# A change to a kernel

A Trainium2 kernel in raw Bass. Each change is traced through the code before it is run; then its result is given, and at the end why.

## The inputs

From the reference program:

~~~python
kernel_name = 'mk_decoder_postln_d1_seqx_r4_2c579a'
~~~

The reference program's inputs, by name, type and shape:

~~~text
x: float32 [8, 512, 256]
ctx_1024: float32 [8, 1024, 256]
L0_attn_Wq: float32 [1024, 256]
L0_attn_Wk: float32 [1024, 256]
L0_attn_Wv: float32 [256, 256]
L0_attn_Wdl: float32 [192, 256]
L0_attn_Wdt: float32 [16, 256]
L0_attn_Wout: float32 [256, 256]
L0_attn_A_log: float32 [16]
L0_attn_dt_bias: float32 [16]
L0_attn_Lp: float32 [16, 12]
L0_attn_ln_g: float32 [256]
L0_attn_ln_b: float32 [256]
L0_xattn_Wq: float32 [256, 256]
L0_xattn_Wk: float32 [256, 256]
L0_xattn_Wv: float32 [256, 256]
L0_xattn_Wo: float32 [256, 256]
L0_xattn_bo: float32 [256]
L0_ffn_gate_w: float32 [32, 256]
L0_ffn_gate_b: float32 [32]
L0_ffn_w1: float32 [32, 257, 1024]
L0_ffn_w2: float32 [32, 1025, 256]
~~~

## The kernel

This version passes the check below. Parts that the changes do not touch are left out, as marked.

~~~python
from contextlib import ExitStack
import numpy as np
import concourse.bass as bass
from concourse import mybir
F32 = mybir.dt.float32
BF16 = mybir.dt.bfloat16
ALU = mybir.AluOpType
ACT = mybir.ActivationFunctionType
AX_X = mybir.AxisListType.X
P = 128
B, T, D = 8, 512, 256
H, S, HD = 16, 64, 16
LV, LEVELS = 12, 10
KV = 1024
E, F = 32, 1024
G = T // P
KD = D // P
PAIRS = H // 2
BLK = 32
BANK = 512
EG = 4
GROUPS = E // EG
FC = F // P
WCOLS = EG * KD * F
assert WCOLS == EG * FC * D
EPS = 1e-5
HL = H * LEVELS
BH = B * H
# ... lines 29 to 36 left out
NCONST = 15
# ... lines 38 to 49 left out
class Shared:
    pass
def negated_abs(nc, out, x):
    return nc.vector.scalar_tensor_tensor(out=out, in0=x, scalar=-1.0, in1=x, op0=ALU.mult, op1=ALU.min)
def log1p_poly(eng, acc, u):
    c = _log1p_coefficients()
    eng.tensor_scalar(acc, u, c[0], None, ALU.mult)
    eng.drain()
    for ck in c[1:]:
        eng.scalar_tensor_tensor(out=acc, in0=acc, scalar=ck, in1=u, op0=ALU.add, op1=ALU.mult)
        eng.drain()
def layer_norm_stats(nc, dve, src, stats, mv):
    for g in range(G):
        nc.vector.bn_stats(stats[:, g, :], src[:, g, :])
    dve.drain()
# ... lines 65 to 70 stand in the diff
        self.index = {s: jobs(names) for s, names in lists.items()}
        sizes = [len(lists[s]) for s in SECTIONS]
        n = dict(zip(SECTIONS, sizes))
        self.per_batch = n["mid"]
        assert self.per_batch % slots == 0
        self.start = {"pro": 0, "first": n["pro"], "mid": n["pro"] + n["first"]}
        self.start["last"] = self.start["mid"] + (B - 2) * n["mid"]
        self.start["tail"] = self.start["last"] + n["last"]
        self.slots = slots
    def slot(self, sec, name):
        return (self.start[sec] + self.index[sec][name]) % self.slots
    def count(self, sec, b, name):
        return self.latest(sec, b, (name, 0))
# ... lines 84 to 90 left out
def sections(eng, body, unrolled=False):
# ... lines 92 to 101 left out
def flags(sec):
    return sec not in ("pro", "tail"), sec in ("mid", "last", "tail"), sec in ("first", "mid")
def sa_pair(sec, i, lag):
# ... lines 105 to 110 stand in the diff
    if section == "pro":
        return ["dl", ("v", 0)], v
    for i in range(PAIRS if now else 4):
        a += [("state", i)] * (sa_pair(section, i, 2) is not None)
        a += [("qk", i)] * now
# ... lines 116 to 121 stand in the diff
    return a, v
ACT_SLOTS, DVE_SLOTS = 2, 2
SA_ACT = Lane({s: sa_jobs(s)[0] for s in SECTIONS}, ACT_SLOTS)
# ... lines 125 to 133 left out
def self_attention(nc, sh, dram):
    with ExitStack() as ctx:
        def sb(name, shape, dt=F32):
# ... lines 137 to 172 stand in the diff
        psV = ctx.enter_context(nc.psum_tensor("psV", [P, DVE_SLOTS, 2 * BANK], F32))
        halves = lambda t: [t[:].rearrange("p a b -> p (a b)")[:, n * T:(n + 1) * T] for n in range(2)]
# ... lines 175 to 178 left out
        dt_loaded, level_loaded, v_loaded = sem("sa_dt_loaded"), sem("sa_level_loaded"), sem("sa_v_loaded")
        qk_loaded, w_loaded, tokens_loaded = sem("sa_qk_loaded"), sem("sa_w_loaded"), sem("sa_tokens_loaded")
        xt_loaded = [sem(f"sa_xt_loaded_{b}") for b in range(B)]
        zeroed, wdt_zeroed, ident_ones, ident_ready = (
            sem("sa_zeroed"), sem("sa_wdt_zeroed"), sem("sa_ident_ones"), sem("sa_ident_ready"))
# ... lines 184 to 187 left out
        act_full, act_evac = sem("sa_act_full"), sem("sa_act_evac")
        dve_full, dve_evac = sem("sa_dve_full"), sem("sa_dve_evac")
        z_ready, expz, poly_ready, lam_used, z_used = (
            sem("sa_z_ready"), sem("sa_expz"), sem("sa_poly_ready"), sem("sa_lam_used"), sem("sa_z_used"))
# ... lines 192 to 197 left out
        rows = lambda name: dram[name].rearrange("(k p) n -> p k n", p=P)
        @block.sync
        def _(sp):
# ... lines 201 to 210 left out
            sp.dma_start(alog[:], dram["A_log"]).then_inc(dt_loaded, 16)
            for b in range(2, B, 2):
                load_x(b)
            sp.dma_start(wv[:], rows("WvT")).then_inc(v_loaded, 16)
            for b in range(1, B, 2):
                load_x(b)
            for dst, src in ((wq, "WqT"), (wk, "WkT")):
                sp.dma_start(dst[:], rows(src)).then_inc(qk_loaded, 16)
            sp.dma_start(wo[:], rows("WoutT")).then_inc(w_loaded, 16)
            for dst, src in ((lng, "ln_g"), (lnb, "ln_b")):
                sp.dma_start(dst[:], dram[src].broadcast_to([P, D])).then_inc(w_loaded, 16)
# ... lines 222 to 227 stand in the diff
                now, prev, nxt = flags(sec)
                def before(i, name):
                    return (name, i - 1) if i else ("before", name, PAIRS - 1)
                def take_a(name, after=None):
                    pe.wait_ge(act_evac, SA_ACT.latest(sec, b, (name, 0), (after, ACT_SLOTS)))
                    return psA[:, SA_ACT.slot(sec, name)]
# ... lines 234 to 236 left out
                def evacuated_a(name):
                    pe.wait_ge(act_evac, SA_ACT.latest(sec, b, (name, ACT_SLOTS)))
                def project_levels(bn):
                    out = take_a("dl")
                    for g in range(G):
                        at = g // 2 * BANK + g % 2 * HL
# ... lines 243 to 338 left out
                def transpose_distances():
                    for n in range(4):
# ... lines 341 to 343 left out
                        for g in range(G):
# ... lines 345 to 350 stand in the diff
                    project_levels(0)
# ... lines 352 to 356 left out
                    pe.wait_ge(zeroed, 3)
                    pe.wait_ge(qk_loaded, 16 * 2)
                    return
                for i in range(PAIRS if now else 4):
# ... lines 361 to 400 left out
                    if i == 7 and sec == "first":
                        pe.wait_ge(w_loaded, 16 * 3)
                    if i == 3 and prev:
                        for r in range(2):
# ... lines 405 to 407 left out
                            for g in range(2):
                                for k in range(KD):
                                    t0 = (2 * r + g) * P
# ... lines 411 to 416 stand in the diff
        def _(act):
            def body(sec, b):
                now, prev, nxt = flags(sec)
                bn = b + 1 if now else 0
                def full(name):
                    act.wait_ge(act_full, SA_ACT.count(sec, b, name))
                    return psA[:, SA_ACT.slot(sec, name)]
# ... lines 424 to 442 left out
                def normalise(r):
                    act.wait_ge(rstd_ready, b * 2 + (r - 1))
                    for g in range(G):
                        dst = n1[:, g, :] if r == 0 else sh.x[:, bass.ds((b - 1) * G, G), :][:, g, :]
# ... lines 447 to 449 left out
                def token_decays():
# ... lines 451 to 453 left out
                    for n in range(4):
                        act.wait_ge(dist_transposed, n + 1)
# ... lines 456 to 461 stand in the diff
                    nc.scalar.activation(alog[:], alog[:], ACT.Exp).then_inc(rate_ready, 1)
# ... lines 463 to 467 left out
                    act.wait_ge(zeroed, 3)
                    return
                for i in range(PAIRS):
# ... lines 471 to 486 left out
                    if i == 1 and sec == "first":
# ... lines 488 to 490 left out
                        nc.scalar.activation(diff[:], diff[:], ACT.Exp, scale=-1.0).then_inc(decay_ready, 1)
# ... lines 492 to 499 left out
                    if i == 5 and nxt:
# ... lines 501 to 506 stand in the diff
        @block.gpsimd
        def _(pool):
            nc.gpsimd.memset(wdt[:], 0.0).then_inc(wdt_zeroed, 1)
# ... lines 510 to 526 left out
            def body(sec, b):
# ... lines 528 to 618 left out
                for i in range(PAIRS):
# ... lines 620 to 625 left out
                    if i == 7 and sec == "first":
                        pool.wait_ge(w_loaded, 16 * 3)
# ... lines 628 to 635 left out
                    if i == 5 and prev:
# ... lines 637 to 642 stand in the diff
            hg = lambda t: t.rearrange("p (h g) -> p h g", g=G)
            lamv = lam[:].rearrange("p g h l -> p h g l")
            def body(sec, b):
                now, prev, nxt = flags(sec)
                bn = b + 1 if now else 0
                def full(name):
                    dve.wait_ge(dve_full, SA_DVE.count(sec, b, name))
                    return psV[:, SA_DVE.slot(sec, name)]
# ... lines 651 to 711 left out
                def decay_sums():
# ... lines 713 to 722 left out
                    nc.vector.tensor_scalar(dt_g, dt_g, alog[:, 0:1], -1.0, ALU.mult, ALU.mult)
                    dve.drain()
# ... lines 725 to 730 stand in the diff
                    dve.wait_ge(dt_loaded, 16 * 3)
# ... lines 732 to 736 left out
                    dve.wait_ge(zeroed, 3)
# ... lines 738 to 742 left out
                for i in range(PAIRS):
# ... lines 744 to 788 left out
                    if i == 5 and nxt:
# ... lines 790 to 809 stand in the diff
    for j in range(EG):
        e = bass.ds(e0 + j, 1)
        if which == 1:
            src = dram["w1"][e, 0:D, :].rearrange("o (p k) n -> p (o k n)", k=KD)
# ... lines 814 to 837 stand in the diff
        return a, v
    now, prev, nxt = section != "tail", section != "first", section in ("first", "mid")
# ... lines 840 to 861 left out
CA_ACT = Lane({s: ca_jobs(s)[0] for s in SECTIONS}, 2)
# ... lines 863 to 865 left out
def cross_attention(nc, sh, dram):
    with ExitStack() as ctx:
        def sb(name, shape, dt=F32):
# ... lines 869 to 883 stand in the diff
        mx = sb("mx", [P, 2, 16, 2])
        nm, nr = sb("nm", [P, 16]), sb("nr", [P, 16])
        NM = sb("NM", [P, 8, 16], BF16)
# ... lines 887 to 893 left out
        P8p, mgp = sb("P8", [P, T]), sb("mg", [P, D])
        P8, mg = P8p[0:E], mgp[0:E]
        m8, nm8, sume, rsum = sb("m8", [E, 8]), sb("nm8", [E, 1]), sb("sume", [E, 1]), sb("rsum", [E, 1])
        P8T = sb("P8T", [P, G, E])
# ... lines 898 to 961 stand in the diff
                             nmT[:]).then_inc(nm_stacked, 16)
# ... lines 963 to 975 stand in the diff
                    else:
                        for q in range(QUADS):
                            sp.wait_ge(stacked[q], (b + 1) * STACKED)
                        load_group_weights(sp, sh, dram, 1, 0, 0)
# ... lines 980 to 986 stand in the diff
                    sp.wait_ge(p8_ready, b)
# ... lines 988 to 1000 stand in the diff
                        load_group_weights(sp, sh, dram, 1, 1, EG)
                        sp.wait_ge(av_done, B * STEPS)
                        load_group_weights(sp, sh, dram, 2, 1, EG)
            sections(sp, body)
            sp.wait_ge(p8_saved, 16 * (B + 1))
        @block.tensor
        def _(pe):
            def body(sec, b):
                now, prev, nxt = flags(sec)
                def take_a(name, after=None):
                    pe.wait_ge(act_evac, CA_ACT.latest(sec, b, (name, 0), (after, 2)))
                    return psA[:, CA_ACT.slot(sec, name)]
# ... lines 1013 to 1015 left out
                def evacuated_a(name):
                    pe.wait_ge(act_evac, CA_ACT.count(sec, b, name) + 2)
                def transpose_x(name, src):
                    out = take_a(name)
                    for k in range(KD):
                        for g in range(G):
                            last = nc.tensor.transpose(out[:, k * T + g * P:k * T + (g + 1) * P],
                                                       src[:, g, k * P:(k + 1) * P], sh.ident[:])
                    last.then_inc(act_full, 1)
                def project_k(hk):
                    out = take_a(("k", hk))
                    for n in range(2):
                        for k in range(KD):
                            last = nc.tensor.matmul(out[:, n * BANK:(n + 1) * BANK], wk[:, k, hk * P:(hk + 1) * P],
                                                    cT[:, k, n * BANK:(n + 1) * BANK], start=(k == 0), stop=(k == KD - 1))
                    last.then_inc(act_full, 1)
                def project_q():
                    out = take_a("q", after="x1T")
                    for hk in range(2):
                        for k in range(KD):
                            last = nc.tensor.matmul(out[:, hk * T:(hk + 1) * T], wq[:, k, hk * P:(hk + 1) * P], x1T[:, k, :],
                                                    start=(k == 0), stop=(k == KD - 1))
                    last.then_inc(act_full, 1)
                def project_v(hv):
                    out = take_a(("v", hv))
                    for c in range(KT):
                        for k in range(KD):
                            last = nc.tensor.matmul(out[:, c * P:(c + 1) * P], cT[:, k, c * P:(c + 1) * P],
                                                    wv[:, k, hv * P:(hv + 1) * P], start=(k == 0), stop=(k == KD - 1))
                    last.then_inc(act_full, 1)
                def max_scores(pos, *ks):
# ... lines 1047 to 1049 left out
                    for k in ks:
                        out = take_v(max_step(pos)[0][k])
                        hh = 4 * (q % 2) + pos % KT // 2
                        g, half = 2 * (pos % 2) + k // 2, k % 2
# ... lines 1054 to 1056 left out
                def max_transpose(pos):
                    for name in max_step(pos)[1]:
                        done = (pos // KT - 1)
                        pe.wait_ge(nm_ready, b * QUADS + done + 1)
                        out = take_v(name)
# ... lines 1062 to 1078 stand in the diff
                        return CA_ACT.count("pro", 0, ("v", 0)) + 2
                    if sec == "last":
# ... lines 1081 to 1083 left out
                def o_transposes(bb, q):
                    out = take_v(("otr", q))
                    pe.wait_ge(acc_evac, bb * QUADS + q + 2)
                    for g in range(G):
# ... lines 1088 to 1117 stand in the diff
                    if maxima:
                        max_scores(s + LEAD, 0, 1)
# ... lines 1120 to 1189 left out
        def _(act):
            act.nop().then_inc(act_evac, 2)
            act.nop().then_inc(acc_evac, 1)
            act.nop().then_inc(x2_copied, 1)
            def body(sec, b):
                now, prev, nxt = flags(sec)
                def full(name):
                    act.wait_ge(act_full, CA_ACT.count(sec, b, name))
                    return psA[:, CA_ACT.slot(sec, name)]
                def to_rows(name, dst):
# ... lines 1200 to 1209 stand in the diff
                    evac_whole(hk, ("k", hk))
                def evac_q():
                    evac_whole(2, "q")
                def evac_v(hv):
# ... lines 1214 to 1224 stand in the diff
                    if now:
                        for pp in range(2):
                            src = full(("s", s, pp))
                            if pp == 0 and (s >= 2 or prev):
                                act.wait_ge(av_done, per_batch(sec, b, STEPS, s - 1))
                            nc.scalar.activation(Pr[:, (2 * s + pp) % 4, :], src, ACT.Exp, scale=CA_SCALE
                                                 ).then_inc(act_evac, 1)
# ... lines 1232 to 1256 left out
                    if s % KT == 0 and ((now and s) or (prev and s == 0)):
                        bb, q = (b, s // KT - 1) if s else (b - 1, 3)
                        act.wait_ge(av_done, (bb * QUADS + q + 1) * KT)
                        nc.scalar.copy(OT[:], acc[:]).then_inc(acc_evac, 1)
# ... lines 1261 to 1275 stand in the diff
                last.then_inc(bo_added, 1)
# ... lines 1277 to 1284 stand in the diff
                        last = nc.gpsimd.tensor_tensor(xs[:, g], xb(b + 1)[:, g], zero[:].broadcast_to([P, D]), ALU.add)
                    last.then_inc(xs_ready, 1)
                    pool.drain()
# ... lines 1288 to 1309 stand in the diff
                    dve.wait_ge(dve_full, CA_DVE.count(sec, b, name))
                    return psV[:, CA_DVE.slot(sec, name)]
# ... lines 1312 to 1337 left out
                def outputs(q):
# ... lines 1339 to 1342 left out
                    for g in range(G):
                        last = nc.vector.tensor_tensor(ov[:, g, 4 * q:4 * q + 4], src[:, g, :, 0:HD],
                                                       rec[:, g].unsqueeze(2).broadcast_to([P, 4, HD]), ALU.mult)
# ... lines 1346 to 1355 stand in the diff
                    return
# ... lines 1357 to 1367 left out
                                nc.vector.tensor_tensor(o2[:, g, :], full(("wo", g))[:, 0:D], xb(b - 1)[:, g, :], ALU.add
                                                        ).then_inc(dve_evac, 1)
# ... lines 1370 to 1415 left out
        def sb(name, shape, dt=F32):
            return ctx.enter_context(nc.sbuf_tensor(name, shape, dt))
        def sem(name):
            return ctx.enter_context(nc.semaphore(name))
        w1 = [t[:].rearrange("p (e k f) -> p e k f", e=EG, k=KD) for t in sh.w1]
        w2 = [t[:].rearrange("p (e c d) -> p e c d", e=EG, c=FC) for t in sh.w2]
# ... lines 1422 to 1438 left out
        b1_full, b1_ready, zeroed, mg_ready = sem("ex_b1"), sem("ex_b1_ready"), sem("ex_zeroed"), sem("ex_mg")
# ... lines 1440 to 1442 left out
        full, summed, var, rstd_ready, y_ready, saved = (
            sem("co_full"), sem("co_summed"), sem("co_var"), sem("co_rstd"), sem("co_y"), sem("co_saved"))
# ... lines 1445 to 1632 left out
def decoder_layer(nc, dram, out):
    sh = Shared()
    with ExitStack() as ctx:
        sh.x = ctx.enter_context(nc.sbuf_tensor("x_tok", [P, B * G, D], F32))
        sh.ident = ctx.enter_context(nc.sbuf_tensor("ident", [P, P], F32))
        sh.identb = ctx.enter_context(nc.sbuf_tensor("identb", [P, P], BF16))
        sh.mhalf = ctx.enter_context(nc.sbuf_tensor("mhalf", [P, 8], F32))
# ... lines 1640 to 1655 stand in the diff
    return np.ascontiguousarray(w.reshape(D, QUADS, 4, HD).transpose(0, 1, 3, 2)).reshape(D, D)
def kernel(**inputs):
# ... lines 1658 to 1662 left out
    arrays = {
# ... lines 1664 to 1669 left out
        "dt_bias": np.ascontiguousarray(np.tile(a["L0_attn_dt_bias"], B)[:, None]),
# ... lines 1671 to 1677 left out
    dram = {n: nc.dram_tensor("in_" + n, v.shape, mybir.dt.from_np(v.dtype), kind="ExternalInput").ap()
            for n, v in arrays.items()}
# ... lines 1680 to 1683 left out
~~~

## The check

Each version is built for the chip and then run in the instruction-level simulator with its race detector on. The run must end, and the outputs must be finite and agree with the reference within bounds. A version can fail by a data race, a semaphore race, a deadlock, NaN or inf, wrong values, a read of memory that it has not written, or a refusal by the build. The simulator fills memory that was never written with NaN and refuses most reads of bytes that still belong to an earlier tile.

## Change 1, to the kernel above

~~~diff
--- before.py
+++ after.py
@@ -65,6 +65,79 @@
     for g in range(G):
         last = nc.vector.bn_aggr(mv[:, g, :], stats[:, g, :])
     return last
+class Region:
+    def __init__(self, tensor):
+        self.tensor, self.at = tensor, 0
+    def take(self, *shape, dt=F32):
+        n = int(np.prod(shape)) * (2 if dt == BF16 else 4) // 4
+        ap = self.tensor[:, self.at:self.at + n]
+        self.at += n
+        assert self.at <= WCOLS
+        names = [f"n{k}" for k in range(len(shape))]
+        sizes = {n: v for n, v in zip(names[1:], shape[1:])}
+        ap = ap.bitcast(BF16) if dt == BF16 else ap
+        return ap if len(shape) == 1 else ap.rearrange(f"p ({' '.join(names)}) -> p {' '.join(names)}", **sizes)
+QUADS, KT = 4, KV // P
+STEPS = QUADS * KT
+LEAD = 12
+TAIL_STEPS = 30
+CA_SCALE = HD ** -0.5
+ROWS = 6 * HD
+Q_PARTS = (0, 0, 0, 1, 1, 2)
+K_PARTS = (0, 1, 2, 0, 1, 0)
+STACKED = 16 * 2 * len(Q_PARTS)
+OUTPUTS, X1T, PROJECT_V1, PROJECT_Q, MERGE, PROJECT_O, NORM = 1, 0, 1, 2, 4, 5, 7
+PROJECT_K, X2T, COPY_X2, GATE, GATE_EXP, TOP8, TOP8_T, PICK, PICK_T = (7, 12), 9, 10, 13, 15, 16, 17, 28, 29
+PROJECT_V0 = 20
+def cross_buffers(nc, sh, ctx):
+    def sem(name):
+        return ctx.enter_context(nc.semaphore(name))
+    c = sh.ca = Shared()
+    early, half, scores, values = Region(sh.w1[0]), Region(sh.w2[0]), Region(sh.w1[1]), Region(sh.w2[1])
+    c.QP, c.R = early.take(2, 3, T, dt=BF16), early.take(KV)
+    c.cT, c.wq, c.KP = early.take(KD, KV), early.take(KD, D), early.take(2, 3, KV, dt=BF16)
+    c.Kst, c.Qst = zip(*((r.take(8, KV, dt=BF16), r.take(8, T, dt=BF16)) for r in (half, scores)))
+    c.x1T, c.xs = half.take(KD, T), half.take(G, D)
+    c.wk, c.wv = scores.take(KD, D), scores.take(KD, D)
+    c.Vc = values.take(KT, H, BLK)
+    c.Pr = values.take(4, 2 * T)
+    c.zero = ctx.enter_context(nc.sbuf_tensor("zero", [P, 1], F32))
+    c.qk_loaded, c.ctx_loaded, c.wv_loaded = sem("ca_wqk"), sem("ca_ctx"), sem("ca_wv")
+    c.whole_ready, c.parts_ready = sem("ca_whole_ready"), sem("ca_parts_ready")
+    c.stacked = [sem(f"ca_stacked_{q}") for q in range(QUADS)]
+    c.vc_zeroed, c.kst_filled = sem("ca_vc_zeroed"), sem("ca_kst_filled")
+def parts(c, eng, ops, n, count, pieces=1):
+    eng.wait_ge(c.whole_ready, count)
+    def cut(t, m):
+        w = KV // pieces
+        if n < 2:
+            return t[:, m * w:(m + 1) * w]
+        return t if pieces == 1 else t[:, m * w // T, m * w % T:m * w % T + w]
+    if n < 2:
+        high, mid, low, r = c.KP[:, n, 0, :], c.KP[:, n, 1, :], c.KP[:, n, 2, :], c.R[:]
+    else:
+        high, mid, low = c.QP[:, :, 0, :], c.QP[:, :, 1, :], c.QP[:, :, 2, :]
+        r = c.R[:].rearrange("p (h t) -> p h t", h=2)
+    zeros = c.zero[:].broadcast_to([P, KV // pieces])
+    if n == 2 and pieces == 1:
+        zeros = c.zero[:].unsqueeze(2).broadcast_to([P, 2, T])
+    for m in range(pieces):
+        ops.tensor_tensor(cut(high, m), cut(r, m), zeros, ALU.add)
+    eng.drain()
+    for m in range(pieces):
+        ops.tensor_tensor(cut(r, m), cut(r, m), cut(high, m), ALU.subtract)
+    eng.drain()
+    for m in range(pieces):
+        ops.tensor_tensor(cut(mid, m), cut(r, m), zeros, ALU.add)
+    eng.drain()
+    for m in range(pieces):
+        ops.tensor_tensor(cut(low, m), cut(r, m), cut(mid, m), ALU.subtract)
+    eng.drain().then_inc(c.parts_ready, 1)
+def stack(c, sp, q):
+    hk, heads, rows = q // 2, slice(4 * (q % 2), 4 * (q % 2) + 4), slice(64 * (q % 2), 64 * (q % 2) + 64)
+    for r in range(6):
+        sp.dma_start(c.Kst[hk][r:ROWS:6, heads], c.KP[rows, hk, K_PARTS[r], :]).then_inc(c.stacked[q], 16)
+        sp.dma_start(c.Qst[hk][r:ROWS:6, heads], c.QP[rows, hk, Q_PARTS[r], :]).then_inc(c.stacked[q], 16)
 SECTIONS = ("pro", "first", "mid", "last", "tail")
 class Lane:
     def __init__(self, lists, slots):
@@ -105,6 +178,7 @@
     now, prev, _ = flags(sec)
     p = i - lag
     return (p if now else None) if p >= 0 else (p + PAIRS if prev else None)
+CROSS_JOBS = {0: ["x1T"], 1: ["cq"], 3: [("ck", 0), ("ck", 1)]}
 def sa_jobs(section):
     now, prev, nxt = flags(section)
     a, v = [], []
@@ -116,6 +190,7 @@
         a += ["yT"] * (i == 2 and prev)
         a += [("ktok", i)] * (sa_pair(section, i, 1) is not None)
         a += ["dl"] * (i == 0 and nxt) + [("v", 1)] * (i == 2 and now) + [("v", 0)] * (i == 5 and nxt)
+        a += CROSS_JOBS.get(i, []) if section == "tail" else []
         v += [("score", i)] * (sa_pair(section, i, 1) is not None)
         v += [("far", i)] * (sa_pair(section, i, 2) is not None)
         v += [("out", 0), ("out", 1)] * (i == 3 and prev)
@@ -137,36 +212,33 @@
             return ctx.enter_context(nc.sbuf_tensor(name, shape, dt))
         def sem(name):
             return ctx.enter_context(nc.semaphore(name))
-        wq, wk = sb("wq", [P, KD, H * S]), sb("wk", [P, KD, H * S])
-        wv, wdl, wo = sb("wv", [P, KD, D]), sb("wdl", [P, KD, HL]), sb("wo", [P, KD, D])
+        ca = sh.ca
+        XT = Region(sh.w1[0]).take(B, KD, T)
+        first, second, third = Region(sh.w1[1]), Region(sh.w2[0]), Region(sh.w2[1])
+        QK, LF, NEAR = first.take(4, 2 * T), first.take(H, G, BLK), first.take(H, G, BLK)
+        wq, wk = second.take(KD, H * S), second.take(KD, H * S)
+        EB, EA, BL = second.take(H * G, 16), second.take(H * G, 8), second.take(5, H * G)
+        second.at = 6144
+        diff = second.take(H, G, BLK)
+        zl, ul, lam, DL = third.take(G, H, LEVELS), third.take(G * HL), third.take(G, H, LEVELS), third.take(G, HL)
+        wv, wdl, wdt, cgb = third.take(KD, D), third.take(KD, HL), third.take(KD, 3 * H), third.take(H, G)
+        sh.cgT = third.take(G, BH)
+        third.at = 4096
+        Y, YT, o, n1 = third.take(G, H * HD), third.take(KD, T), third.take(G, D), third.take(G, D)
+        wo = sb("wo", [P, KD, D])
         lp = sb("lp", [P, HL])
         lng, lnb = sb("lng", [P, D]), sb("lnb", [P, D])
-        XT = sb("XT", [P, B, KD, T])
-        wdt, dtb, alog = sb("wdt", [P, KD, 3 * H]), sb("dtb", [P, 1]), sb("alog", [P, 1])
-        DL = sb("DL", [P, G, HL])
+        dtb, alog = sb("dtb", [P, 1]), sb("alog", [P, 1])
         V = sb("V", [P, G, D])
-        zl = sb("zl", [P, G, H, LEVELS])
-        ul = sb("ul", [P, G * HL])
-        lam = sb("lam", [P, G, H, LEVELS])
         LC = sb("LC", [P, ZERO + 1])
         VPF = sb("VPF", [P, G, 5, H])
         VP = sb("VP", [P, 2, G, 5, 2 * HD])
         upper = sb("upper", [P, G, H, 4])
         CF = sb("CF", [P, G, 4, H])
-        diff = sb("diff", [P, H, G, BLK])
-        cgb = sb("cgb", [P, H, G])
-        EA, EB = sb("EA", [P, H * G, 8]), sb("EB", [P, H * G, 16])
-        BL = sb("BL", [P, 5, H * G])
-        LF = sb("LF", [P, H, G, BLK])
-        NEAR = sb("NEAR", [P, H, G, BLK])
-        QK = sb("QK", [P, 4, 2 * T])
         Kt = sb("Kt", [P, T])
         Mst = sb("Mst", [P, SLOTS, HD])
         WT = sb("WT", [P, 2, 2, G, BLK])
         tmp = sb("tmp", [P, G, 4, 2 * HD])
-        Y = sb("Y", [P, G, H * HD])
-        YT = sb("YT", [P, KD, T])
-        o, n1 = sb("o", [P, G, D]), sb("n1", [P, G, D])
         stats, mv = sb("stats", [P, G, 6]), sb("mv", [P, G, 2])
         rstd, shift = sb("rstd", [P, G, 1]), sb("shift", [P, G, 1])
         psA = ctx.enter_context(nc.psum_tensor("psA", [P, ACT_SLOTS, 2 * BANK], F32))
@@ -222,6 +294,15 @@
             for b in range(B):
                 sp.dma_start(sh.x[:, G * b:G * (b + 1), :], dram["x"][b].rearrange("(g p) d -> p g d", p=P)
                              ).then_inc(tokens_loaded, 16)
+            sp.wait_ge(act_full, SA_ACT.count("last", B - 1, ("qk", 0)))
+            sp.dma_start(ca.wq[:], rows("cWqT")).then_inc(ca.qk_loaded, 16)
+            sp.dma_start(ca.cT[:], dram["ctxT"][:, 0:KV].rearrange("(k p) t -> p k t", p=P)).then_inc(ca.ctx_loaded, 16)
+            sp.wait_ge(act_full, SA_ACT.count("last", B - 1, ("qk", PAIRS - 1)))
+            sp.dma_start(ca.wk[:], rows("cWkT")).then_inc(ca.qk_loaded, 16)
+            sp.dma_start(ca.wv[:], rows("cWvT")).then_inc(ca.wv_loaded, 16)
+            sp.wait_ge(ca.parts_ready, 2)
+            stack(ca, sp, 0)
+            stack(ca, sp, 1)
         @block.tensor
         def _(pe):
             def body(sec, b):
@@ -345,6 +426,29 @@
                             last = nc.tensor.transpose(bank(BANKS_DIST[n])[:, g * P:(g + 1) * P],
                                                        dist[:, n, g * P:(g + 1) * P], sh.ident[:])
                         last.then_inc(dist_transposed, 1)
+                def cross_tokens():
+                    out = take_a("x1T")
+                    for k in range(KD):
+                        for g in range(G):
+                            last = nc.tensor.transpose(out[:, k * T + g * P:k * T + (g + 1) * P],
+                                                       sh.x[:, g, k * P:(k + 1) * P], sh.ident[:])
+                    last.then_inc(act_full, 1)
+                def cross_queries():
+                    pe.wait_ge(ca.qk_loaded, 16 * 2)
+                    out = take_a("cq")
+                    evacuated_a("x1T")
+                    for hk in range(2):
+                        for k in range(KD):
+                            last = nc.tensor.matmul(out[:, hk * T:(hk + 1) * T], ca.wq[:, k, hk * P:(hk + 1) * P],
+                                                    ca.x1T[:, k, :], start=(k == 0), stop=(k == KD - 1))
+                    last.then_inc(act_full, 1)
+                def cross_keys(hk):
+                    out = take_a(("ck", hk))
+                    for n in range(2):
+                        for k in range(KD):
+                            last = nc.tensor.matmul(out[:, n * BANK:(n + 1) * BANK], ca.wk[:, k, hk * P:(hk + 1) * P],
+                                                    ca.cT[:, k, n * BANK:(n + 1) * BANK], start=(k == 0), stop=(k == KD - 1))
+                    last.then_inc(act_full, 1)
                 if sec == "pro":
                     pe.wait_ge(level_loaded, 16 * 3)
                     pe.wait_ge(xt_loaded[0], 16)
@@ -411,6 +515,15 @@
                                     last = nc.tensor.matmul(out[:, g * D:(g + 1) * D], YT[:, k, t0:t0 + P], wo[:, k, :],
                                                             start=(k == 0), stop=(k == KD - 1))
                             last.then_inc(dve_full, 1)
+                    if sec == "tail":
+                        if i == 0:
+                            cross_tokens()
+                        if i == 1:
+                            cross_queries()
+                        if i == 3:
+                            pe.wait_ge(ca.ctx_loaded, 16)
+                            cross_keys(0)
+                            cross_keys(1)
             sections(pe, body, unrolled=True)
             pe.drain()
         @block.scalar
@@ -456,6 +569,12 @@
                         last = nc.scalar.copy(sh.dec[:, :, n, :], bank(BANKS_DIST[n]).rearrange("p (g c) -> p g c", g=G))
                     last.then_inc(dec_ready, 1)
                     act.drain().then_inc(dve_evac, DVE_SLOTS)
+                def cross_whole(name, count):
+                    src = full(name)
+                    if count:
+                        act.wait_ge(ca.parts_ready, count)
+                    nc.scalar.copy(ca.R[:], src).then_inc(act_evac, 1)
+                    act.drain().then_inc(ca.whole_ready, 1)
                 if sec == "pro":
                     act.nop().then_inc(act_evac, ACT_SLOTS)
                     act.wait_ge(dt_loaded, 16 * 3)
@@ -501,6 +620,14 @@
                         distances()
                     if i == 6 and nxt:
                         decays()
+                    if sec == "tail" and i == 0:
+                        nc.scalar.copy(ca.x1T[:].rearrange("p k t -> p (k t)"), full("x1T")).then_inc(act_evac, 1)
+                    if sec == "tail" and i == 1:
+                        cross_whole("cq", 0)
+                    if sec == "tail" and i == 4:
+                        cross_whole(("ck", 0), 1)
+                    if sec == "tail" and i == 6:
+                        cross_whole(("ck", 1), 2)
                     if i == 7 and prev:
                         normalise(1)
             sections(act, body)
@@ -637,6 +764,13 @@
                         scale_by_lng()
                     if i == 7 and prev:
                         layer_norm_factors(1)
+                    if i == 1 and sec == "tail":
+                        pool.wait_ge(lam_used, B)
+                        pool.wait_ge(act_full, SA_ACT.count("last", B - 1, ("qk", PAIRS - 1)))
+                        nc.gpsimd.memset(ca.Vc[:], 0.0)
+                        pool.drain()
+                        nc.gpsimd.memset(ca.Vc[:, :, :, HD:HD + 1], 1.0).then_inc(ca.vc_zeroed, 1)
+                        nc.gpsimd.memset(ca.Kst[0][ROWS:ROWS + 32], -1.0).then_inc(ca.kst_filled, 1)
             sections(pool, body)
         @block.vector
         def _(dve):
@@ -725,6 +859,7 @@
                     nc.vector.tensor_tensor_scan(out=cg, data0=ones, data1=dt_g, initial=0.0, op0=ALU.mult, op1=ALU.add
                                                  ).then_inc(cg_ready, 1)
                 if sec == "pro":
+                    nc.vector.memset(ca.zero[:], 0.0)
                     dve.wait_ge(level_loaded, 16 * 3)
                     dve.wait_ge(expz, 1)
                     log1p_poly(nc.vector, lam[:].rearrange("p g h l -> p (g h l)"), ul[:])
@@ -790,20 +925,12 @@
                         level_factors()
                     if i == 7 and nxt:
                         block_factors()
+                    if sec == "tail" and i == 1:
+                        parts(ca, dve, nc.vector, 2, 1)
+                    if sec == "tail" and i == 4:
+                        parts(ca, dve, nc.vector, 0, 2)
             sections(dve, body)
             dve.drain()
-class Region:
-    def __init__(self, tensor):
-        self.tensor, self.at = tensor, 0
-    def take(self, *shape, dt=F32):
-        n = int(np.prod(shape)) * (2 if dt == BF16 else 4) // 4
-        ap = self.tensor[:, self.at:self.at + n]
-        self.at += n
-        assert self.at <= WCOLS
-        names = [f"n{k}" for k in range(len(shape))]
-        sizes = {n: v for n, v in zip(names[1:], shape[1:])}
-        ap = ap.bitcast(BF16) if dt == BF16 else ap
-        return ap if len(shape) == 1 else ap.rearrange(f"p ({' '.join(names)}) -> p {' '.join(names)}", **sizes)
 def load_group_weights(sp, sh, dram, which, n, e0):
     dst = sh.w1[n][:] if which == 1 else sh.w2[n][:]
     dst = dst.rearrange("p (e c) -> p e c", e=EG)
@@ -814,24 +941,12 @@
         else:
             src = dram["w2"][e, 0:F, :].rearrange("o (p c) n -> p (o c n)", c=FC)
         sp.dma_start(dst[:, j, :], src).then_inc((sh.w1_loaded if which == 1 else sh.w2_loaded)[n], 16)
-QUADS, KT = 4, KV // P
-STEPS = QUADS * KT
-LEAD = 12
-TAIL_STEPS = 30
-CA_SCALE = HD ** -0.5
-ROWS = 6 * HD
-Q_PARTS = (0, 0, 0, 1, 1, 2)
-K_PARTS = (0, 1, 2, 0, 1, 0)
-STACKED = 16 * 2 * len(Q_PARTS)
-OUTPUTS, X1T, PROJECT_V1, PROJECT_Q, MERGE, PROJECT_O, NORM = 1, 0, 1, 2, 4, 5, 7
-PROJECT_K, X2T, COPY_X2, GATE, GATE_EXP, TOP8, TOP8_T, PICK, PICK_T = (7, 12), 9, 10, 13, 15, 16, 17, 28, 29
-PROJECT_V0 = 20
 def max_step(pos):
     return [("m", pos, k) for k in range(4)], ([("nmT", pos // KT - 1)] if pos % KT == 0 and pos else [])
 def ca_jobs(section):
     a, v = [], []
     if section == "pro":
-        a = ["x1T", "q", ("k", 0), ("k", 1), ("v", 0)]
+        a = [("v", 0)]
         for pos in range(LEAD):
             m, n = max_step(pos)
             v += m + n
@@ -869,15 +984,10 @@
             return ctx.enter_context(nc.sbuf_tensor(name, shape, dt))
         def sem(name):
             return ctx.enter_context(nc.semaphore(name))
-        early, half, scores, values = Region(sh.w1[0]), Region(sh.w2[0]), Region(sh.w1[1]), Region(sh.w2[1])
-        KP, QP = early.take(2, 3, KV, dt=BF16), early.take(2, 3, T, dt=BF16)
-        R, cT, wq = early.take(KV), early.take(KD, KV), early.take(KD, D)
-        Kst, Qst = zip(*((r.take(8, KV, dt=BF16), r.take(8, T, dt=BF16)) for r in (half, scores)))
-        x1T, xs = half.take(KD, T), half.take(G, D)
-        wk, wv = scores.take(KD, D), scores.take(KD, D)
-        Vc = values.take(KT, H, BLK)
-        Pr = values.take(4, 2 * T)
-        wo, zero = sb("cwo", [P, KD, D]), sb("zero", [P, 1])
+        ca = sh.ca
+        KP, QP, R, cT, wq, Kst, Qst, x1T, xs, wk, wv, Vc, Pr, zero = (
+            ca.KP, ca.QP, ca.R, ca.cT, ca.wq, ca.Kst, ca.Qst, ca.x1T, ca.xs, ca.wk, ca.wv, ca.Vc, ca.Pr, ca.zero)
+        wo = sb("cwo", [P, KD, D])
         gw = sb("gw", [P, KD, E])
         gb, bo = sb("gb", [E, 1]), sb("bo", [P, D])
         x2T, oT = sb("x2T", [P, KD, T]), sb("oT", [P, KD, T])
@@ -898,64 +1008,30 @@
         psA = ctx.enter_context(nc.psum_tensor("cpsA", [P, 2, 2 * BANK], F32))
         psV = ctx.enter_context(nc.psum_tensor("cpsV", [P, 3, BANK], F32))
         acc = ctx.enter_context(nc.psum_tensor("cacc", [P, BANK], F32))
-        qk_loaded, w_loaded, ctx_loaded, zeroed = sem("ca_wqk"), sem("ca_w"), sem("ca_ctx"), sem("ca_zeroed")
+        ctx_loaded, whole_ready, parts_ready, stacked = ca.ctx_loaded, ca.whole_ready, ca.parts_ready, ca.stacked
+        w_loaded, zeroed = sem("ca_w"), sem("ca_zeroed")
         act_full, act_evac = sem("ca_act_full"), sem("ca_act_evac")
         dve_full, dve_evac = sem("ca_dve_full"), sem("ca_dve_evac")
-        whole_ready, parts_ready = sem("ca_whole_ready"), sem("ca_parts_ready")
-        stacked = [sem(f"ca_stacked_{q}") for q in range(QUADS)]
         nm_ready, nmt_ready, nm_stacked = sem("ca_nm_ready"), sem("ca_nmt_ready"), sem("ca_nm_stacked")
         av_done, acc_evac, o_ready = sem("ca_av_done"), sem("ca_acc_evac"), sem("ca_o_ready")
         var, rstd_ready = sem("ca_var"), sem("ca_rstd")
         bo_added, x2_ready, x2_copied, xs_ready = sem("ca_bo_added"), sem("ca_x2"), sem("ca_x2_copied"), sem("ca_xs")
         l_ready, e_ready, p8_ready, p8_saved = sem("ca_l"), sem("ca_e"), sem("ca_p8"), sem("ca_p8_saved")
         block = ctx.enter_context(nc.Block())
-        def parts(eng, ops, n, count, pieces=1):
-            eng.wait_ge(whole_ready, count)
-            def cut(t, c):
-                w = KV // pieces
-                if n < 2:
-                    return t[:, c * w:(c + 1) * w]
-                return t if pieces == 1 else t[:, c * w // T, c * w % T:c * w % T + w]
-            if n < 2:
-                high, mid, low, r = KP[:, n, 0, :], KP[:, n, 1, :], KP[:, n, 2, :], R[:]
-            else:
-                high, mid, low = QP[:, :, 0, :], QP[:, :, 1, :], QP[:, :, 2, :]
-                r = R[:].rearrange("p (h t) -> p h t", h=2)
-            zeros = zero[:].broadcast_to([P, KV // pieces])
-            if n == 2 and pieces == 1:
-                zeros = zero[:].unsqueeze(2).broadcast_to([P, 2, T])
-            for c in range(pieces):
-                ops.tensor_tensor(cut(high, c), cut(r, c), zeros, ALU.add)
-            eng.drain()
-            for c in range(pieces):
-                ops.tensor_tensor(cut(r, c), cut(r, c), cut(high, c), ALU.subtract)
-            eng.drain()
-            for c in range(pieces):
-                ops.tensor_tensor(cut(mid, c), cut(r, c), zeros, ALU.add)
-            eng.drain()
-            for c in range(pieces):
-                ops.tensor_tensor(cut(low, c), cut(r, c), cut(mid, c), ALU.subtract)
-            eng.drain().then_inc(parts_ready, 1)
         ctx_b = lambda b: dram["ctxT"][:, bass.ds(b * KV, KV)].rearrange("(k p) t -> p k t", p=P)
         xb = lambda b: sh.x[:, bass.ds(b * G, G), :]
         @block.sync
         def _(sp):
-            for dst, src in ((wq, "cWqT"), (wk, "cWkT")):
-                sp.dma_start(dst[:], dram[src].rearrange("(k p) n -> p k n", p=P)).then_inc(qk_loaded, 16)
-            sp.dma_start(cT[:], ctx_b(0)).then_inc(ctx_loaded, 16)
-            for dst, src in ((wv, "cWvT"), (wo, "cWoT"), (gw, "gateT")):
+            for dst, src in ((wo, "cWoT"), (gw, "gateT")):
                 sp.dma_start(dst[:], dram[src].rearrange("(k p) n -> p k n", p=P)).then_inc(w_loaded, 16)
             sp.dma_start(bo[:], dram["bo"].broadcast_to([P, D])).then_inc(w_loaded, 16)
             sp.dma_start(gb[:], dram["gate_b"]).then_inc(w_loaded, 16)
-            def stack(b, q, free=None):
-                hk, heads, rows = q // 2, slice(4 * (q % 2), 4 * (q % 2) + 4), slice(64 * (q % 2), 64 * (q % 2) + 64)
+            def stack_later(b, q, free):
                 if free is not None:
                     sp.wait_ge(act_full, free)
                 if q == 0:
                     sp.wait_ge(parts_ready, b * 3 + 2)
-                for r in range(6):
-                    sp.dma_start(Kst[hk][r:ROWS:6, heads], KP[rows, hk, K_PARTS[r], :]).then_inc(stacked[q], 16)
-                    sp.dma_start(Qst[hk][r:ROWS:6, heads], QP[rows, hk, Q_PARTS[r], :]).then_inc(stacked[q], 16)
+                stack(ca, sp, q)
             def stack_max(b, q):
                 sp.wait_ge(nmt_ready, b * QUADS + q + 1)
                 sp.dma_start(Qst[q // 2][ROWS:ROWS + 3, 4 * (q % 2):4 * (q % 2) + 4, :].rearrange("p h t -> p (h t)"),
@@ -963,13 +1039,11 @@
             def body(sec, b):
                 now, prev, nxt = flags(sec)
                 if sec == "pro":
-                    stack(0, 0)
                     sp.wait_ge(parts_ready, 3)
-                    stack(0, 1)
+                    stack(ca, sp, 2)
                     stack_max(0, 0)
-                    stack(0, 2)
                 if now:
-                    stack(b, 3, free=CA_ACT.count(sec, b, ("s", 0, 1)) if prev else None)
+                    stack_later(b, 3, free=CA_ACT.count(sec, b, ("s", 0, 1)) if prev else None)
                     sp.wait_ge(act_full, CA_ACT.count(sec, b, ("v", 1)))
                     if nxt:
                         sp.dma_start(cT[:], ctx_b(b + 1)).then_inc(ctx_loaded, 16)
@@ -980,7 +1054,7 @@
                     stack_max(b, 1)
                     stack_max(b, 2)
                     if nxt:
-                        stack(b + 1, 0, free=CA_ACT.count(sec, b, ("s", 8, 1)))
+                        stack_later(b + 1, 0, free=CA_ACT.count(sec, b, ("s", 8, 1)))
                 if nxt:
                     sp.wait_ge(parts_ready, b * 3 + 6)
                 if prev:
@@ -988,13 +1062,13 @@
                     sp.dma_start(sh.p8_dram[:, bass.ds((b - 1) * T, T)], P8).then_inc(p8_saved, 16)
                 if now:
                     if nxt:
-                        stack(b + 1, 1, free=CA_ACT.count(sec, b, ("s", 16, 1)))
+                        stack_later(b + 1, 1, free=CA_ACT.count(sec, b, ("s", 16, 1)))
                     else:
                         sp.wait_ge(act_full, CA_ACT.count(sec, b, ("s", 16, 1)))
                         load_group_weights(sp, sh, dram, 2, 0, 0)
                     stack_max(b, 3)
                     if nxt:
-                        stack(b + 1, 2, free=CA_ACT.count(sec, b, ("s", 24, 1)))
+                        stack_later(b + 1, 2, free=CA_ACT.count(sec, b, ("s", 24, 1)))
                         stack_max(b + 1, 0)
                     else:
                         sp.wait_ge(act_full, CA_ACT.count(sec, b, ("s", STEPS - 1, 1)))
@@ -1062,17 +1136,17 @@
                         nc.tensor.transpose(out[:, 0:P // 2].bitcast(BF16), NM[:].rearrange("p a b -> p (a b)"),
                                             sh.identb[:]).then_inc(dve_full, 1)
                 def values(bb, s):
-                    q, c = s // KT, s % KT
-                    if c == 0:
+                    q, chunk = s // KT, s % KT
+                    if chunk == 0:
                         pe.wait_ge(acc_evac, bb * QUADS + q + 1)
                         if q == 0:
                             pe.wait_ge(act_evac, v0_evacuated(bb))
                         if q == 2:
                             evacuated_a(("v", 1))
                     for jj in range(4):
-                        last = nc.tensor.matmul(acc[BLK * jj:BLK * (jj + 1), :], Vc[:, c, 4 * q + jj, :],
+                        last = nc.tensor.matmul(acc[BLK * jj:BLK * (jj + 1), :], Vc[:, chunk, 4 * q + jj, :],
                                                 Pr[:, (2 * s + jj // 2) % 4, (jj % 2) * T:(jj % 2 + 1) * T],
-                                                start=(c == 0), stop=(c == KT - 1))
+                                                start=(chunk == 0), stop=(chunk == KT - 1))
                     last.then_inc(av_done, 1)
                 def v0_evacuated(bb):
                     if sec == "first":
@@ -1088,30 +1162,26 @@
                         last = nc.tensor.transpose(out[:, g * P:(g + 1) * P], OT[:, g * P:(g + 1) * P], sh.ident[:])
                     last.then_inc(dve_full, 1)
                 if sec == "pro":
-                    transpose_x("x1T", sh.x[:, 0:G, :])
-                    pe.wait_ge(qk_loaded, 16 * 2)
-                    project_q()
-                    pe.wait_ge(ctx_loaded, 16)
-                    project_k(0)
-                    project_k(1)
-                    pe.wait_ge(w_loaded, 16 * 5)
-                    project_v(0)
-                    pe.wait_ge(zeroed, 4)
                     for pos in range(LEAD):
                         max_scores(pos, 0, 1, 2, 3)
                         max_transpose(pos)
+                        if pos == 1:
+                            pe.wait_ge(ca.wv_loaded, 16)
+                            project_v(0)
+                    pe.wait_ge(w_loaded, 16 * 4)
+                    pe.wait_ge(ca.kst_filled, 2)
                     return
                 for s in range(STEPS if now else TAIL_STEPS):
-                    q, c = s // KT, s % KT
+                    q, chunk = s // KT, s % KT
                     if now:
-                        if c == 0:
+                        if chunk == 0:
                             pe.wait_ge(nm_stacked, (b * QUADS + q + 1) * 16)
                         for pp in range(2):
                             out = take_a(("s", s, pp))
                             for n in range(2):
                                 hh = 4 * (q % 2) + 2 * pp + n
                                 last = nc.tensor.matmul(out[:, n * T:(n + 1) * T],
-                                                        Kst[q // 2][0:ROWS + 3, hh, c * P:(c + 1) * P],
+                                                        Kst[q // 2][0:ROWS + 3, hh, chunk * P:(chunk + 1) * P],
                                                         Qst[q // 2][0:ROWS + 3, hh, :], start=True, stop=True)
                             last.then_inc(act_full, 1)
                     maxima = now and (nxt or s + LEAD < STEPS)
@@ -1200,10 +1270,7 @@
                     nc.scalar.copy(dst[:].rearrange("p k t -> p (k t)"), full(name)).then_inc(act_evac, 1)
                 def evac_whole(n, name):
                     src = full(name)
-                    if sec != "pro":
-                        act.wait_ge(parts_ready, (b + 1) * 3 + (n + 1) % 3)
-                    elif n < 2:
-                        act.wait_ge(parts_ready, n + 1)
+                    act.wait_ge(parts_ready, (b + 1) * 3 + (n + 1) % 3)
                     nc.scalar.copy(R[:], src).then_inc(act_evac, 1)
                     act.drain().then_inc(whole_ready, 1)
                 def evac_k(hk):
@@ -1214,11 +1281,7 @@
                     src = full(("v", hv)).rearrange("p (c h d) -> p c h d", c=KT, d=HD)
                     nc.scalar.copy(Vc[:, :, 8 * hv:8 * hv + 8, 0:HD], src).then_inc(act_evac, 1)
                 if sec == "pro":
-                    to_rows("x1T", x1T)
-                    evac_q()
-                    evac_k(0)
-                    evac_k(1)
-                    act.wait_ge(zeroed, 4)
+                    act.wait_ge(ca.vc_zeroed, 1)
                     evac_v(0)
                     return
                 for s in range(STEPS if now else TAIL_STEPS):
@@ -1261,15 +1324,11 @@
             sections(act, body)
         @block.gpsimd
         def _(pool):
-            for t in (Vc, NM, P8p, mgp):
-                nc.gpsimd.memset(t[:], 0.0)
-            pool.drain()
-            nc.gpsimd.memset(Vc[:, :, :, HD:HD + 1], 1.0).then_inc(zeroed, 1)
-            pool.drain()
-            for k in Kst:
-                nc.gpsimd.memset(k[ROWS:ROWS + 32], -1.0).then_inc(zeroed, 1)
-            pool.drain()
-            pool.wait_ge(zeroed, 4)
+            for t in (NM, P8p, mgp):
+                last = nc.gpsimd.memset(t[:], 0.0)
+            last.then_inc(zeroed, 1)
+            parts(ca, pool, nc.gpsimd, 1, 3, pieces=4)
+            nc.gpsimd.memset(Kst[1][ROWS:ROWS + 32], -1.0).then_inc(ca.kst_filled, 1)
             def add_bo(b):
                 for g in range(G):
                     last = nc.gpsimd.tensor_tensor(xb(b)[:, g], xb(b)[:, g], bo[:], ALU.add)
@@ -1277,8 +1336,7 @@
             def body(sec, b):
                 now, prev, nxt = flags(sec)
                 if sec == "pro":
-                    pool.wait_ge(w_loaded, 16 * 5)
-                    pool.wait_ge(act_full, CA_ACT.count("pro", 0, "x1T"))
+                    pool.wait_ge(w_loaded, 16 * 4)
                     add_bo(0)
                 if nxt:
                     for g in range(G):
@@ -1288,22 +1346,20 @@
                     add_bo(b + 1)
                     for q in range(QUADS):
                         pool.wait_ge(stacked[q], b * STACKED + STACKED)
-                    parts(pool, nc.gpsimd, 2, b * 3 + 4, pieces=4)
+                    parts(ca, pool, nc.gpsimd, 2, b * 3 + 4, pieces=4)
                 if prev:
                     pool.wait_ge(var, b)
                     nc.gpsimd.tensor_tensor(rstd[:, :, 0], mv[:, :, 1], sh.eps[:, 0:G], ALU.add)
                     pool.drain()
                     nc.gpsimd.tensor_tensor(rstd[:, :, 0], rstd[:, :, 0], sh.mhalf[:, 0:G], ALU.pow).then_inc(rstd_ready, 1)
                 if nxt:
-                    parts(pool, nc.gpsimd, 0, b * 3 + 5, pieces=4)
-                    parts(pool, nc.gpsimd, 1, b * 3 + 6, pieces=4)
+                    parts(ca, pool, nc.gpsimd, 0, b * 3 + 5, pieces=4)
+                    parts(ca, pool, nc.gpsimd, 1, b * 3 + 6, pieces=4)
             sections(pool, body)
         @block.vector
         def _(dve):
             dve.nop().then_inc(dve_evac, 3)
             dve.nop().then_inc(p8_saved, 16)
-            nc.vector.memset(zero[:], 0.0)
-            dve.drain().then_inc(zeroed, 1)
             def body(sec, b):
                 now, prev, nxt = flags(sec)
                 def full(name):
@@ -1346,10 +1402,8 @@
                     dve.drain().then_inc(o_ready, 1)
                     dve.nop().then_inc(dve_evac, 1)
                 if sec == "pro":
-                    for count, n in enumerate((2, 0, 1)):
-                        parts(dve, nc.vector, n, count + 1)
-                    dve.wait_ge(w_loaded, 16 * 5)
-                    dve.wait_ge(zeroed, 4)
+                    dve.wait_ge(zeroed, 1)
+                    dve.wait_ge(w_loaded, 16 * 4)
                     for pos in range(LEAD):
                         max_jobs(pos, 0, 1, 2, 3)
                         max_rows(pos)
@@ -1640,16 +1694,16 @@
         sh.eps = ctx.enter_context(nc.sbuf_tensor("eps", [P, 8], F32))
         sh.mT = ctx.enter_context(nc.sbuf_tensor("mT", [P, KD, E, B], F32))
         sh.p8_dram = nc.dram_tensor("p8_scratch", (E, B * T), F32, kind="Internal").ap()
-        with ExitStack() as attn:
-            sh.dec = attn.enter_context(nc.sbuf_tensor("dec", [P, G, 4, BH], F32))
-            sh.cgT = attn.enter_context(nc.sbuf_tensor("cgT", [P, G, BH], F32))
-            sh.tconst = attn.enter_context(nc.sbuf_tensor("tconst", [P, NCONST], F32))
-            self_attention(nc, sh, dram)
         with ExitStack() as weights:
             sh.w1, sh.w2 = ([weights.enter_context(nc.sbuf_tensor(f"w{k}_{n}", [P, WCOLS], F32)) for n in range(2)]
                             for k in (1, 2))
             sh.w1_loaded, sh.w2_loaded = ([weights.enter_context(nc.semaphore(f"w{k}_loaded_{n}")) for n in range(2)]
                                           for k in (1, 2))
+            cross_buffers(nc, sh, weights)
+            with ExitStack() as attn:
+                sh.dec = attn.enter_context(nc.sbuf_tensor("dec", [P, G, 4, BH], F32))
+                sh.tconst = attn.enter_context(nc.sbuf_tensor("tconst", [P, NCONST], F32))
+                self_attention(nc, sh, dram)
             cross_attention(nc, sh, dram)
             experts_and_combine(nc, sh, dram, out)
 def _heads_inner(w):
~~~

### Trace

1. The diff, hunk by hunk.
- `Region` and constants move up the file, and `parts` and `stack` move to module level. `cross_buffers` lays the cross buffers in w1[0], w1[1], w2[0], w2[1] with new semaphores; `early` is reordered to QP, R, cT, wq, KP.
- `CROSS_JOBS` adds tail jobs x1T, cq, ck0, ck1 to psA.
- Self-attention buffers move into the four weight tensors.
- SP in self-attention loads ca.wq, cT, wk, wv, then runs `stack` 0 and 1.
- PE, ACT and DVE tails do the cross prologue; Pool memsets Vc and Kst[0].
- The cross-attention prologue drops that work; `w_loaded` falls to 16*4; Pool does `parts(...,1,3)`.
- `decoder_layer` allocates the weights before self-attention.

2. Layouts in fp32 words, WCOLS = 8192.
- w1[0], self: XT batch b at [1024b, 1024b+1024). Cross: QP 0–1536, R 1536–2560, cT 2560–4608, wq 4608–5120, KP 5120–8192.
- w1[1], self: QK 0–4096, LF 4096–6144, NEAR 6144–8192. Cross: Kst[1] 0–4096, Qst[1] 4096–6144, wk 6144–6656, wv 6656–7168.
- w2[0], self: wq 0–2048, wk 2048–4096, EB 4096–5120, EA 5120–5632, BL 5632–5952, diff 6144–8192. Cross: Kst[0] 0–4096, Qst[0] 4096–6144, x1T 6144–7168, xs 7168–8192.
- w2[1], self: zl, ul, lam, DL 0–2560, wv to 3072, wdl to 3392, wdt to 3488, cgb to 3552, cgT to 4064, Y, YT, o, n1 4096–8192. Cross: Vc 0–4096, Pr 4096–8192.
No `assert self.at <= WCOLS` fires. The SBUF total cannot be formed, since several tensors are left out.

3. Do the first SP loads overwrite live XT? ca.wq and cT cover XT batches 2 to 4. `sp.wait_ge(act_full, SA_ACT.count("last", B - 1, ("qk", 0)))` is met by a PE matmul of batch 7. The Trainium skill, "PSUM — Partial Sum Buffer", states that matmuls start and complete in program order, so the PE reads of batches 2 to 4 are finished by then.

4. Do the second SP loads overwrite live data? `ca.wk` and `ca.wv` land on words 6144–7168 of w1[1], which is NEAR for heads 0 to 7 (128 words per head). The only guard is `sp.wait_ge(act_full, SA_ACT.count("last", B - 1, ("qk", PAIRS - 1)))`, the PE projection at i = 7 of the last section.
- By `sa_pair(section, i, 1)`, score job i handles pair i-1, so pairs 0 to 3 are scored at i = 1 to 4.
- Before qk 7, PE takes psV slots for later score and far jobs. With DVE_SLOTS = 2, taking a job needs the `dve_evac` of the job two back, so score 6 and far 6 need score 5 and far 5 evacuated. If DVE reads NEAR while evacuating scores, heads 0 to 7 are covered.
- The readers of NEAR and the body of `take_v` are left out, so this point is not decided by printed lines.

5. x1T over diff. `diff` is written by ACT at `i == 1 and sec == "first"` and perhaps in `decays()` under `nxt`. The ACT copy in the tail waits for a PE job of the tail, one whole section of PE/DVE handshakes after the last `nxt` section. The readers of diff are left out; if DVE read diff per batch for `level_factors` or `block_factors`, those stand under `nxt` and last run at b = 6.

6. x1T source. PE reads `sh.x[:, g, ...]`, g = 0..3, batch 0, written by ACT `normalise(1)` at b = 1 or by a later left-out step. Subsequent `act_evac` waits chain it to PE. `cross_queries` calls `evacuated_a("x1T")`, which needs count + 2, matching the nop offset of ACT_SLOTS, so the x1T copy completes before the matmul.

7. ACT slot order in the tail. Job list: i=0 state, ktok, x1T; i=1 state, cq; i=2 yT; i=3 ck0, ck1. ACT evacuates cq at i=1, ck0 at i=4, ck1 at i=6, all in list order. PE takes ck1 once yT is freed, which ACT does at i=2. The PE loop runs to 4 in the tail, so i=3 is reached.

8. Handshake on R. `whole_ready` 1 (cq) releases DVE `parts(…,2,1)`, giving `parts_ready` 1. ACT waits for 1, copies ck0, `whole_ready` 2, DVE `parts(…,0,2)`, `parts_ready` 2, ACT copies ck1, `whole_ready` 3. Can DVE at tail i=4 block on ACT i=4 while ACT waits on DVE? The ck0 copy of ACT i=4 itself waits only for `parts_ready` 1 and PE's ck0, and PE i=3 needs `qk_loaded` and `ctx_loaded`, both issued from waits in the last section. No cycle forms. R, QP and KP overlay XT batches 0–2 and 5–7, read by PE before the tail matmuls that release these writes. `ca.zero` is memset by DVE in pro; `log1p_poly` drains afterwards.

9. Pool memsets. Vc overlays zl to cgT, guarded by `lam_used >= B` and qk 7. wv's last PE read, ("v", 1) at i = 2 of last, precedes qk 7. Readers of cgb and cgT are left out. The Kst[0] memset hits partitions 96–127 of wq/wk, last read by qk 7, which is waited for. The Vc zero fill is drained before the ones column.

10. `stack(ca, sp, 0)` and 1 write Kst[0] rows 0–95 and Qst[0] over EB, EA, BL, after `parts_ready >= 2`, a DVE drain at tail i=4. DVE's last reads of those factors fall in the last section, earlier. Both stacks use hk = 0, whose KP part is done at count 2. SP ends the block without waiting on `stacked[0]` and `stacked[1]`; the `max_scores` wait lines are left out, though `q` is formed there and a stacked wait was needed in the passing version too.

11. Cross prologue. Pool's `parts(…,1,3)` finds `whole_ready` 3 and raises `parts_ready` to 3; SP then stacks 2 into Kst[1] and Qst[1] over QK and LF, dead after the first block. Pool's memset of Kst[1] rows 96–127 is disjoint from rows 0–95. `kst_filled` reaches 2 from two increments. The prologue `max_scores` precede that wait; positions 0–11 use q = 0, 1, Kst[0], filled in the first block.
`project_v(0)` reads cT with no `ctx_loaded` wait in this block; PE waited for 16 in the tail, same engine. `w_loaded` has four DMAs, 64. Later counts `b * 3 + 4` and `(b + 1) * 3 + …` keep their values, since three parts and one ctx load precede as before. `v0_evacuated` uses the count of ("v", 0), which follows the shorter list.

12. Removed waits. `add_bo(0)` lost the x1T wait; that transpose now lies in the earlier block, which ends in `pe.drain()`. `zeroed` has one increment, on the last of three Pool memsets. The Trainium skill, "GPSIMD Engine Reference", gives completion per instruction across all eight cores, each core serving its own partitions in turn, so NM and P8p are written by then. DVE's prologue waits with `dve.wait_ge(zeroed, 1)`.

13. Weighing. No printed line yields a certain fault. The riskiest new accesses are the wk/wv DMAs over NEAR, closed only through the qk 7 wait and the psV slot chain, and the Vc memset over cgb and cgT, closed by `pool.wait_ge(lam_used, B)`. A data race there remains possible, but the printed lines point to a pass.

Verdict before the run: it passes the check (chance of passing: 57 in 100).

### Result

The version failed with a data race.

~~~text
RaceCondition: Serialization hazard (Pool instruction with Q7 core 6 writing SBUF partitions 96-111 then Pool instruction with Q7 core 0 writing SBUF partitions 96-111): the earlier instruction is Pool instruction #486 and engine Pool is only synchronized with Pool instructions through #485 when the current instruction issues; two Q7 cores both reading, or both writing, the same 16 SBUF partitions at the same time can corrupt data and hang the Pool engine (seen on trn2 hardware). Make the Pool engine wait for the earlier instruction's completion before it issues the current one.
Earlier instruction:
I-8421 :  PL Memset out=[dt.float32@w2_1_set+16:[[8192, 128], [32, 128]]] mode=Const constant=1065353216  update:S[ca_vc_zeroed]++1
Current instruction:
I-8422 :  PL Memset out=[dt.bfloat16@w2_0_set+1572864:[[16384, 32], [1, 8192]]] mode=Const constant=49024  update:S[ca_kst_filled]++1
~~~

## Trying a fix

The message names two Pool memsets: the earlier, #486, sets the ones column of `ca.Vc` on 128 partitions, so Q7 core 6 writes 96-111; the current one fills `ca.Kst[0][ROWS:ROWS + 32]`. `ROWS` is 96, and cores are counted from the operand's start partition, so core 0 writes 96-111 too. The only `pool.drain()` of the change stands before the ones memset and orders Pool through #485. The new `Kst[0]` line, without the drain that preceded the old fills, set it off. A repair needs a drain between the two memsets, which keeps the work in the tail. The old drain after the fills is gone as well: later full-partition Pool work likely follows `Kst[0]`, and `add_bo(0)` follows `Kst[1]`, so both need one.

~~~diff
--- before.py
+++ after.py
@@ -771,5 +771,7 @@
                         pool.drain()
                         nc.gpsimd.memset(ca.Vc[:, :, :, HD:HD + 1], 1.0).then_inc(ca.vc_zeroed, 1)
+                        pool.drain()
                         nc.gpsimd.memset(ca.Kst[0][ROWS:ROWS + 32], -1.0).then_inc(ca.kst_filled, 1)
+                        pool.drain()
             sections(pool, body)
         @block.vector
@@ -1330,4 +1332,5 @@
             parts(ca, pool, nc.gpsimd, 1, 3, pieces=4)
             nc.gpsimd.memset(Kst[1][ROWS:ROWS + 32], -1.0).then_inc(ca.kst_filled, 1)
+            pool.drain()
             def add_bo(b):
                 for g in range(G):
~~~

The drains finish each full-partition Pool instruction before a fill that starts at partition 96, and each fill before the next full-partition one; `parts` already ends in a drain before the `Kst[1]` fill. No semaphore count or buffer size changes, and a drain waits only for Pool's own work, so no deadlock is added. The remaining risk is a second race hidden by this stop, above all in overlays whose readers are left out, such as `NEAR` and `cgb`. Chance of passing: 72 in 100.

The patched version passed the check.

The run confirms that the three drains clear the reported hazard and that no second fault stops the check; the patched version was not run on a chip. The patch is a cure: Pool finishes one memset before it issues the next. It keeps the change whole and gives up only overlap inside Pool. The drains after the `Kst[0]` and `Kst[1]` fills were not tested alone, and the former rests on left-out lines.

## Why change 1 failed

The deciding rule comes from the message: two Q7 cores may not both read, or both write, the same 16 SBUF partitions at once, even in different tensors. Whether they meet on trn2 depends on timing. The Trainium skill, "GPSIMD Engine Reference", says consecutive Pool instructions are no barrier between cores; `then_inc` does not hold Pool back. Before the change, `pool.drain()` stood before `for k in Kst:` and after the loop.

The trace in hindsight. Step 9 visited both memsets but tested only overlap with older readers: "The Kst[0] memset hits partitions 96–127 of wq/wk, last read by qk 7, which is waited for." It noted the drain before the ones column and not the missing one after it.

Step 11 closed the `Kst[1]` memset as "disjoint from rows 0–95" without looking at its successor, `add_bo(0)`. Step 12, "Removed waits", omitted the `pool.drain()` lines removed around `for k in Kst:`. Its phrase "each core serving its own partitions in turn" holds for the three memsets it speaks of, which all start at partition 0. It does not carry over to operands with different start partitions: core k handles partitions start+16k to start+16k+15.

Comparing the removed Pool block with the new one settles it: a drain stood on each side of the fills, and the change put none directly before or after the `Kst[0]` fill. Step 13's "No printed line yields a certain fault" was therefore false.

To carry over. When Pool instructions are moved or regrouped, list every `pool.drain()` that was dropped and compare the start partitions and the partition ranges of the instructions that no drain or wait separates. Where two Pool compute instructions make different cores both read, or both write, the same 16 SBUF partitions, a drain or completion wait must stand between them even when the tensors differ. A memset starting at partition 96 beside a 128-partition Pool write is one such pair.
